# A change to a kernel

A Trainium2 kernel in raw Bass. Each change is traced through the code before it is run; then its result is given, and at the end why.

## The inputs

The reference program's inputs, by name, type and shape:

~~~text
x: float32 [8, 128, 512]
itok_B_0_7: int32 [8]
condB_codebook: float32 [8]
itok_B_2_6: int32 [8]
itok_B_3_7: int32 [8]
L0_cond_W: float32 [512, 512]
L0_cond_Wr: float32 [8, 512]
L0_cond_A: float32 [8, 16, 512]
L0_cond_B: float32 [8, 512, 16]
L1_cond_weight: float32 [512, 512]
L1_cond_scale_log: float32 [512, 4, 1]
L1_cond_lora_A: float32 [64, 512]
L1_cond_lora_B: float32 [512, 64]
L2_cond_W_gate: float32 [1376, 512]
L2_cond_W_up: float32 [1376, 512]
L2_cond_W_down: float32 [512, 1376]
L2_cond_A_gate: float32 [1, 16, 16, 512]
L2_cond_B_gate: float32 [1, 16, 1376, 16]
L2_cond_A_up: float32 [1, 16, 16, 512]
L2_cond_B_up: float32 [1, 16, 1376, 16]
L2_cond_A_down: float32 [1, 16, 16, 1376]
L2_cond_B_down: float32 [1, 16, 512, 16]
L3_cond_A: float32 [8, 512, 16]
L3_cond_B: float32 [8, 16, 512]
~~~

## The kernel

This version passes the check below. Parts that the changes do not touch are left out, as marked.

~~~python
from contextlib import ExitStack
import concourse.bass as bass
from concourse import mybir
ALU = mybir.AluOpType
ACT = mybir.ActivationFunctionType
AX_X = mybir.AxisListType.X
F32 = mybir.dt.float32
F32R = mybir.dt.float32r
BF16 = mybir.dt.bfloat16
I32 = mybir.dt.int32
P = 128
D = 512
KC = D // P
NB = 8
BT = 128
TOK = NB * BT
H = TOK // 2
HB = NB // 2
E = 8
R = 16
R1 = 64
NCB = 8
F = 1376
NJ = -(-F // P)
FP = NJ * P
AW = E * R + E
G4 = 4
STACKED = 2 * G4 * R
UP_PARTS = 16 * 12
GATE, UP, TDOWN, SPARE, DOWN = 0, 1, 2, 3, 4
def program(nc, t):
    with ExitStack() as ctx:
        cursor = [-(-nc.sbuf_base // 64) * 64]
        def sb(name, shape, dt=F32, at=None):
            n = 4
            for s in shape[1:]:
                n *= s
            off = cursor[0] if at is None else at
            if at is None:
                cursor[0] += -(-n // 64) * 64
            return nc.alloc_sbuf_tensor_at(name, list(shape), dt, offset=off)
        def sem(name):
            return ctx.enter_context(nc.semaphore(name))
        ps = ctx.enter_context(nc.psum_tensor("ps", [P, 8, 512], F32))
        y = sb("y", [P, KC, TOK])
        y_hi = sb("y_hi", [P, KC, TOK], F32R)
        y_lo = sb("y_lo", [P, KC, TOK], F32R)
        aw = sb("aw", [P, KC, AW])
        consts = sb("consts", [P, P + 2 * H + 2 * E + 2])
        ident = consts[:, 0:P]
# ... lines 51 to 54 left out
        masks = P + 2 * E + 2
        up_mask = consts[:, masks:masks + H]
        pair_mask = consts[:, masks + H:masks + 2 * H]
        lang_i = sb("lang_i", [P, NB], I32)
# ... lines 59 to 77 left out
        region = cursor[0]
# ... lines 79 to 91 left out
        KB = 1024
        wgu_hi = sb("wgu_hi", [P, 2, 2, KC, P], F32R, at=region)
        wgu_lo = sb("wgu_lo", [P, 2, 2, KC, P], F32R, at=region + 8 * KB)
        wd_hi = sb("wd_hi", [P, 2, D], F32R, at=region + 16 * KB)
        wd_lo = sb("wd_lo", [P, 2, D], F32R, at=region + 20 * KB)
        bl = sb("bl", [P, 2, 2, 2, P], F32R, at=region + 24 * KB)
        ad = sb("ad", [P, 2, HB, G4, R], F32R, at=region + 28 * KB)
        act_hi = sb("act_hi", [P, 2, H], F32R, at=region2 + 16 * KB)
        act_lo = sb("act_lo", [P, 2, H], F32R, at=region2 + 20 * KB)
        act = sb("act", [P, 2, H], at=region2 + 24 * KB)
        silu_g = sb("silu_g", [P, 2, H], at=region2 + 28 * KB)
        tg = sb("tg", [P, 2, H], F32R, at=region2)
        tu = sb("tu", [P, 2, H], F32R, at=region2 + 4 * KB)
        td = sb("td", [P, H], F32R, at=region2 + 8 * KB)
# ... lines 106 to 112 left out
        ag = sb("ag", [P, 4, KC, 2, 2, 2, R], F32R)
# ... lines 114 to 116 left out
        a3r = sb("a3r", [P, 2, D])
        a3 = sb("a3", [P, 4, D], F32R)
        b3r = sb("b3r", [P, NB, KC, R])
        b_part = sb("b_part", [P, D])
        b3 = sb("b3", [P, KC, NB, G4, R], F32R, at=early)
        idx = sb("idx", [1, 2 * NB], I32)
        idle = sb("idle", [P, 512], BF16)
        assert cursor[0] <= nc.sbuf_usable_end
        ld_aw, ld_l1, ld_c, ld_masks, ld_cb, ld_slog, ld_lang, ld_w1, ld_w0, ld_b0, ld_idx = (
            sem(n) for n in ("ld_aw", "ld_l1", "ld_c", "ld_masks", "ld_cb", "ld_slog", "ld_lang", "ld_w1", "ld_w0", "ld_b0", "ld_idx"))
        ld_x = [sem("ld_x0"), sem("ld_x1")]
        ld_ag, ld_ad, ld_b3 = sem("ld_ag"), sem("ld_ad"), sem("ld_b3")
        ld_bd, ld_a3 = sem("ld_bd"), sem("ld_a3")
# ... lines 130 to 133 left out
        s_delta, s_hlog, s_l0, s_ght, s_w1t, s_l1 = (
            sem(n) for n in ("s_delta", "s_hlog", "s_l0", "s_ght", "s_w1t", "s_l1"))
        s_ta, s_g, s_u, s_d, s_td, s_dn, s_t3, s_o3 = (
            sem(n) for n in ("s_ta", "s_g", "s_u", "s_d", "s_td", "s_dn", "s_t3", "s_o3"))
        a_dc, a_es, a_exp, a_yh, a_w0, a_b0, a_gh, a_w1t = (
            sem(n) for n in ("a_dc", "a_es", "a_exp", "a_yh", "a_w0", "a_b0", "a_gh", "a_w1t"))
        a_th, a_silu, a_ah, a_wg, a_wd, a_bl = (sem(n) for n in ("a_th", "a_silu", "a_ah", "a_wg", "a_wd", "a_bl"))
        v_chain, v_rs, v_cb, v_dm, v_gate, v_y, v_yl, v_w0, v_gh, v_q, v_w1t = (
            sem(n) for n in ("v_chain", "v_rs", "v_cb", "v_dm", "v_gate", "v_y", "v_yl", "v_w0",
                             "v_gh", "v_q", "v_w1t"))
        v_step, a_step, p_yl, p_b0, v_w, v_idle, a_l1, v_l1 = (sem(n) for n in ("v_step", "a_step", "p_yl", "p_b0", "v_w", "v_idle", "a_l1", "v_l1"))
        v_tm, v_tl, v_act, v_al, v_wg, v_wd, v_ad, v_bl, v_out = (
            sem(n) for n in ("v_tm", "v_tl", "v_act", "v_al", "v_wg", "v_wd", "v_ad", "v_bl", "v_out"))
        p_chain, p_n, p_w, p_ag, p_ad, p_bd, p_a3, p_b3 = (
            sem(n) for n in ("p_chain", "p_n", "p_w", "p_ag", "p_ad", "p_bd", "p_a3", "p_b3"))
        def by_group(v, o):
            return v[:, KC * o:KC * (o + 1)].unsqueeze(2).to_broadcast([P, KC, P])
        def groups(v):
            return v.rearrange("p (g n) -> p g n", g=KC)
        def half(h):
            return slice(h * H, (h + 1) * H)
        y_lo_by = {0: (v_yl, KC), 1: (p_yl, KC), 2: (p_yl, 2 * KC), 3: (p_yl, 3 * KC)}
        y_lo_by.update({v: (v_yl, KC * (v - 2)) for v in range(4, 7)})
        w1_by = ((p_w, 1), (p_w, 2), (v_w, 1), (p_w, 3))
        last_y_lo = ((p_yl, 3 * KC + 1), (v_yl, 4 * KC + 1), (p_yl, 3 * KC + 2), (v_yl, 4 * KC + 2))
        quant_order = [(k, o) for pair in ((0, 1), (2, 3)) for k in range(6, 0, -1) for o in pair]
        def ad_raw(j, h):
            return adr[:, HB * h:HB * (h + 1), bass.ds(j, 1), :].rearrange("p b j r -> p b (j r)")
        block = ctx.enter_context(nc.Block())
        @block.sync
        def _(sp):
            def chunks(ap):
                return ap.rearrange("(c p) n -> p c n", p=P)
            xv, w1v, w0v = chunks(t["x"]), chunks(t["w1"]), chunks(t["w0"])
            def load_x(h):
                for c in range(0, KC, 2):
                    sp.dma_start(y[:, c:c + 2, half(h)], xv[:, c:c + 2, half(h)]).then_inc(ld_x[h], 16)
            sp.dma_start(lora1[:], t["lora1"].rearrange("r (u n) -> r u n", u=2)).then_inc(ld_l1, 16)
            sp.dma_start(cbk[:], t["cb"].partition_broadcast(P)).then_inc(ld_cb, 16)
            sp.dma_start(slog[:].rearrange("p (c g) -> p c g", g=KC), chunks(t["slog"])).then_inc(ld_slog, 16)
            sp.dma_start(aw[:], chunks(t["aw"])).then_inc(ld_aw, 16)
            load_x(0)
            for c in range(0, KC, 2):
                sp.dma_start(w0[:, c:c + 2], w0v[:, c:c + 2]).then_inc(ld_w0, 16)
            sp.dma_start(lang_i[:], t["lang"].partition_broadcast(P)).then_inc(ld_lang, 16)
            sp.dma_start(consts[:, 0:masks], t["consts"][:, 0:masks]).then_inc(ld_c, 16)
            for c in range(0, KC, 2):
                sp.dma_start(w1[:, c:c + 2], w1v[:, c:c + 2]).then_inc(ld_w1, 16)
            load_x(1)
            sp.dma_start(b0[:], t["b0"]).then_inc(ld_b0, 16)
            sp.dma_start(idx[:, 0:NB], t["idx2"]).then_inc(ld_idx, 16)
            sp.dma_start(idx[:, NB:2 * NB], t["idx3"]).then_inc(ld_idx, 16)
            sp.dma_start(consts[:, masks:], t["consts"][:, masks:]).then_inc(ld_masks, 16)
            sp.wait_ge(ld_idx, 32)
            def adapter2(b):
                return sp.value_load(idx[0:1, b:b + 1], min_val=0, max_val=15)
            def adapter3(b):
                return sp.value_load(idx[0:1, NB + b:NB + b + 1], min_val=0, max_val=7)
            def grouped(tile_ap, b2):
                return tile_ap[b2 * G4 * R:(b2 + 1) * G4 * R]
            def repeated(ap):
                r, n = ap.shape
                return ap.unsqueeze(0).to_broadcast([G4, r, n])
            def load_a(b):
                sp.dma_start(agr[:, b], t["agu"][bass.ds(adapter2(b), 1)].rearrange("a p n -> (a p) n")).then_inc(ld_ag, 16)
            def load_ad(b):
                sp.dma_start(adr[:, b], t["ad"][bass.ds(adapter2(b), 1)].rearrange("a p n -> (a p) n")).then_inc(ld_ad, 16)
            def load_b3(b):
                i3 = adapter3(b)
                sp.dma_start(b3r[:, b], t["b3"][bass.ds(i3, 1)].rearrange("a p n -> (a p) n")).then_inc(ld_b3, 16)
            def load_bd_a3(h):
                if h == 1:
                    sp.wait_ge(p_bd, 2)
                    sp.wait_ge(p_a3, 2)
                for b in range(HB):
                    i2 = adapter2(HB * h + b)
                    i3 = adapter3(HB * h + b)
                    sp.dma_start(grouped(bdr[:, b // 2], b % 2),
                                 repeated(t["bd"][bass.ds(i2, 1)].rearrange("a r n -> (a r) n"))).then_inc(ld_bd, 16)
                    sp.dma_start(grouped(a3r[:, b // 2], b % 2),
                                 repeated(t["a3"][bass.ds(i3, 1)].rearrange("a r n -> (a r) n"))).then_inc(ld_a3, 16)
            def load_wgu(j, q, s, h):
                if not (isinstance(q, int) and q == 0):
                    sp.wait_ge(a_wg, 2 * q + s - 1)
                    sp.wait_ge(v_wg, 2 * q + s - 1)
                    sp.wait_ge(v_bl, 2 * q + s - 1)
                sp.dma_start(wgu[:, s], t["wgu"][bass.ds(j, 1)].rearrange("j p n -> (j p) n")).then_inc(ld_wgu[s], 16)
                for b in range(HB):
                    src = t["bgu"][bass.ds(bl_idx[HB * h + b], 1), bass.ds(j, 1)].rearrange("a j r n -> (a j r) n")
                    sp.dma_start(grouped(blr[:, s, b // 2].rearrange("p u f -> p (u f)"), b % 2),
                                 repeated(src)).then_inc(ld_bl[s], 16)
            def load_wd(j, q, s):
                if not (isinstance(q, int) and q == 0):
                    sp.wait_ge(a_wd, 2 * q + s - 1)
                    sp.wait_ge(v_wd, 2 * q + s - 1)
                sp.dma_start(wd[:, s], t["wd"][bass.ds(j, 1)].rearrange("j p n -> (j p) n")).then_inc(ld_wd[s], 16)
            def stack_up(h):
                sp.wait_ge(a_th, h + 1)
                sp.wait_ge(v_tl, h + 1)
                for u, dst in enumerate((tg, tu)):
                    for b in range(2):
                        to, row = b * G4 * R, (u * 2 + b) * 2 * R
                        for src, rows, at_ in ((t_hi, 2 * R, 0), (t_hi, R, 2 * R), (t_lo, R, 3 * R)):
                            sp.dma_start(dst[to + at_:to + at_ + rows, h].bitcast(F32),
                                            src[row:row + rows].bitcast(F32)).then_inc(ld_t, 16)
# ... lines 239 to 274 left out
                    load_wd(j, n // 2, n % 2)
                    if h == 0:
                        load_wgu(j - 9, (n + 2) // 2, n % 2, 1)
            ov = t["out"].rearrange("(c p) n -> p c n", p=P)
            for h in range(2):
                for c in range(KC):
                    sp.wait_ge(v_out, KC * h + c + 1)
                    sp.dma_start(ov[:, c, half(h)], y[:, c, half(h)]).then_inc(st_out, 16)
            sp.wait_ge(st_out, 16 * 2 * KC)
        @block.tensor
        def _(pe):
            def three(out, w_hi, w_lo, r_hi, r_lo, start, stop):
                nc.tensor.matmul(out, w_hi, r_hi, start=start, stop=False, skip_group_check=True)
                nc.tensor.matmul(out, w_hi, r_lo, start=False, stop=False, skip_group_check=True)
                return nc.tensor.matmul(out, w_lo, r_hi, start=False, stop=stop, skip_group_check=True)
            def y_ready(group):
                pe.wait_ge(a_yh, KC * (group + 1))
                pe.wait_ge(*y_lo_by[group])
            def keep_warm(bank, n):
                for _ in range(n):
                    nc.tensor.matmul(ps[:, bank], idle[:, 0:P], idle[:], start=True, stop=True)
            pe.wait_ge(v_idle, 1)
            keep_warm(7, 13)
            pe.wait_ge(a_l1, 1)
            pe.wait_ge(v_l1, 1)
            for o in range(KC):
                three(ps[:, o], lora1_hi[:, 0, o * P:(o + 1) * P], lora1_lo[:, 0, o * P:(o + 1) * P],
                      lora1_hi[:, 1], lora1_lo[:, 1], True, True).then_inc(s_delta, 1)
            def router(h):
                pe.wait_ge(ld_x[h], 32)
                for b in range(HB * h, HB * (h + 1)):
                    out = ps[:, 4 + b // 2, (b % 2) * AW:(b % 2 + 1) * AW]
                    for c in range(KC):
                        last = nc.tensor.matmul(out, y[:, c, b * BT:(b + 1) * BT], aw[:, c],
                                                start=(c == 0), stop=(c == KC - 1))
                    if b % 2:
                        last.then_inc(s_hlog, 1)
            pe.wait_ge(ld_aw, 16)
            router(0)
            def l0_base(h, o):
                for c in range(KC):
                    if h == 0 and o == 0:
                        pe.wait_ge(a_w0, c + 1)
                        pe.wait_ge(v_w0, c + 1)
                    three(ps[:, 4 * h + o], w0_hi[:, c, o * P:(o + 1) * P], w0_lo[:, c, o * P:(o + 1) * P],
                          y_hi[:, c, half(h)], y_lo[:, c, half(h)], c == 0, False)
            def l0_lora(h):
                pe.wait_ge(a_b0, 1)
                pe.wait_ge(p_b0, 1)
                pe.wait_ge(a_gh, h + 1)
                pe.wait_ge(v_gh, h + 1)
                for o in range(KC):
                    three(ps[:, 4 * h + o], b0_hi[:, o * P:(o + 1) * P], b0_lo[:, o * P:(o + 1) * P],
                          gh_hi[:, half(h)], gh_lo[:, half(h)], False, True).then_inc(s_l0, 1)
# ... lines 329 to 348 left out
            def w1_transpose(o):
                pe.wait_ge(v_y, o + 1)
                pe.wait_ge(*w1_by[o])
                for c in range(KC):
                    last = nc.tensor.transpose(ps[:, o, c * P:(c + 1) * P], w1q[:, o, c * P:(c + 1) * P], ident)
                last.then_inc(s_w1t, 1)
            w1_transpose(0)
            l0_base(1, 1)
            w1_transpose(1)
            l0_lora(1)
            def l1(h, o):
                pe.wait_ge(a_w1t, o + 1)
                pe.wait_ge(v_w1t, o + 1)
                for c in range(KC):
                    last = three(ps[:, 4 * h + o], w1t_hi[:, o, c], w1t_lo[:, o, c],
                                 y_hi[:, c, half(h)], y_lo[:, c, half(h)], c == 0, c == KC - 1)
                last.then_inc(s_l1, 1)
            def t_up(h):
                y_ready(4 + h)
                pe.wait_ge(p_ag, h + 1)
                for p in range(2):
                    out = ps[:, SPARE, p * 2 * BT:(p + 1) * 2 * BT]
                    cols = slice(h * H + p * 2 * BT, h * H + (p + 1) * 2 * BT)
                    for c in range(KC):
                        w = ag[:, 2 * h + p, c].rearrange("p u b s r -> p (u b s r)")
                        nc.tensor.matmul(out, w, y_hi[:, c, cols], start=(c == 0), stop=False, skip_group_check=True)
                        last = nc.tensor.matmul(out, w, y_lo[:, c, cols], start=False, stop=(c == KC - 1), skip_group_check=True)
                last.then_inc(s_ta, 1)
            y_ready(2)
            l1(0, 0)
            l1(0, 1)
            w1_transpose(2)
            w1_transpose(3)
# ... lines 382 to 388 left out
            l1(1, 3)
            def gate_or_up(which, bank, s, h, done):
                for c in range(KC):
                    three(ps[:, bank], wgu_hi[:, s, which, c], wgu_lo[:, s, which, c],
                          y_hi[:, c, half(h)], y_lo[:, c, half(h)], c == 0, False)
                pe.wait_ge(ld_t, UP_PARTS * (h + 1))
                tt = tg if which == 0 else tu
                for p in range(2):
                    last = nc.tensor.matmul(ps[:, bank, p * 2 * BT:(p + 1) * 2 * BT], bl[:, s, p, which],
                                            tt[:, h, p * 2 * BT:(p + 1) * 2 * BT], start=False, stop=(p == 1),
                                            skip_group_check=True)
                last.then_inc(done, 1)
            def gate(q, s, h, first=False):
                n = 2 * q + s
                pe.wait_ge(a_wg, n + 1)
                pe.wait_ge(v_wg, n + 1)
                pe.wait_ge(v_bl, n + 1)
                if not first:
                    pe.wait_ge(a_silu, n)
                gate_or_up(0, GATE, s, h, s_g)
            def up(q, s, h, first=False):
                if not first:
                    pe.wait_ge(v_act, 2 * q + s)
                gate_or_up(1, UP, s, h, s_u)
            def t_down(q, s, first):
                n = 2 * q + s
                pe.wait_ge(a_ah, n + 1)
                pe.wait_ge(v_al, n + 1)
                pe.wait_ge(p_ad, n + 1)
                pe.wait_ge(v_ad, n + 1)
                for p in range(2):
                    cols = slice(p * 2 * BT, (p + 1) * 2 * BT)
                    out = ps[:, TDOWN, cols]
                    w = ad[:, s, 2 * p:2 * p + 2].rearrange("p b g r -> p (b g r)")
                    nc.tensor.matmul(out, w, act_hi[:, s, cols], start=(first and p == 0), stop=False,
                                     skip_group_check=True)
                    last = nc.tensor.matmul(out, w, act_lo[:, s, cols], start=False, stop=False,
                                            skip_group_check=True)
                return last
            def down(q, s, first=False):
                n = 2 * q + s
                pe.wait_ge(a_wd, n + 1)
                pe.wait_ge(v_wd, n + 1)
                for o in range(KC):
                    last = three(ps[:, DOWN + o], wd_hi[:, s, o * P:(o + 1) * P], wd_lo[:, s, o * P:(o + 1) * P],
                                 act_hi[:, s], act_lo[:, s], first, False)
                last.then_inc(s_d, 1)
            def down_lora(h):
                pe.wait_ge(p_bd, 2 * (h + 1))
                pe.wait_ge(v_tl, 3 + 2 * h)
                for o in range(KC):
                    for p in range(2):
                        cols = slice(p * 2 * BT, (p + 1) * 2 * BT)
                        last = nc.tensor.matmul(ps[:, DOWN + o, cols], bd[:, 2 * h + p, o * P:(o + 1) * P], td[:, cols],
                                                start=False, stop=(p == 1), skip_group_check=True)
                    last.then_inc(s_dn, 1)
            def t_three(h):
                pe.wait_ge(p_b3, h + 1)
                if h == 0:
                    y_ready(6)
                for c in range(KC):
                    for part, y_part in enumerate((y_hi, y_lo)):
                        if h == 1 and part == 0:
                            pe.wait_ge(a_yh, KC * 7 + c + 1)
                        if h == 1 and part == 1:
                            by, n = last_y_lo[c]
                            pe.wait_ge(by, n)
                        for p in range(2):
                            w = b3[:, c, HB * h + 2 * p:HB * h + 2 * p + 2].rearrange("p b g r -> p (b g r)")
                            cols = slice(h * H + p * 2 * BT, h * H + (p + 1) * 2 * BT)
                            last = nc.tensor.matmul(ps[:, SPARE, p * 2 * BT:(p + 1) * 2 * BT], w, y_part[:, c, cols],
                                                    start=(c == 0 and part == 0 and p == 0), stop=(c == KC - 1 and part == 1),
                                                    skip_group_check=True)
                last.then_inc(s_t3, 1)
            def out_three(h, o, bank):
                if h == 0 and o > 0:
                    pe.wait_ge(v_out, o)
                pe.wait_ge(p_a3, 2 * (h + 1))
                pe.wait_ge(v_tl, 4 + 2 * h)
                for p in range(2):
                    cols = slice(p * 2 * BT, (p + 1) * 2 * BT)
                    last = nc.tensor.matmul(ps[:, bank, cols], a3[:, 2 * h + p, o * P:(o + 1) * P], td[:, cols],
                                            start=(p == 0), stop=True, skip_group_check=True)
                last.then_inc(s_o3, 1)
            for h in range(2):
                n0 = NJ * h
                def at(j):
                    return (n0 + j) // 2, (n0 + j) % 2
                y_ready(4 + h)
# ... lines 478 to 481 left out
                if h == 0:
                    pe.wait_ge(v_tm, 1)
                    t_up(1)
                gate(*at(1), h)
                up(*at(1), h)
                if h == 1:
                    t_three(0)
                pe.wait_ge(v_y, KC * (4 if h == 0 else 5))
                if h == 1:
                    pe.wait_ge(v_tm, 3)
# ... lines 492 to 511 left out
                        down(q + i, s)
                if h == 1:
                    out_three(0, 3, SPARE)
                t_down(*at(NJ - 1), False).then_inc(s_td, 1)
                down(*at(NJ - 1))
            down_lora(1)
            keep_warm(GATE, 6)
            pe.wait_ge(v_out, KC)
            t_three(1)
            keep_warm(GATE, 8)
            pe.wait_ge(v_tm, 6)
            for o in range(KC):
                out_three(1, o, (GATE, UP, TDOWN, SPARE)[o])
        @block.scalar
        def _(act_e):
            def cast(out, in_):
                return nc.scalar.activation(out, in_, ACT.Copy)
            def split_y(h, c):
                return cast(y_hi[:, c, half(h)], y[:, c, half(h)]).then_inc(a_yh, 1)
            def result_hi(layer, h):
                if layer < 2:
                    act_e.wait_ge((s_l0, s_l1)[layer], KC * (h + 1))
                for c in range(KC):
                    act_e.wait_ge(v_y, KC * (2 * layer + h) + c + 1)
                    split_y(h, c)
            def quant_add(events):
                for k, o in events:
                    act_e.wait_ge(v_step, quant_order.index((k, o)) + 1)
                    nc.scalar.activation(w1q[:, o], w1q[:, o], ACT.Identity, bias=step[:, k - 1:k]).then_inc(a_step, 1)
            act_e.wait_ge(ld_l1, 16)
            cast(lora1_hi[:], lora1[:]).then_inc(a_l1, 1)
            act_e.wait_ge(ld_slog, 16)
            nc.scalar.activation(scale[:], slog[:], ACT.Exp).then_inc(a_es, 1)
# ... lines 545 to 571 left out
            def w1t_split(o):
                act_e.wait_ge(s_w1t, o + 1)
                cast(w1t_hi[:, o].rearrange("p c n -> p (c n)"), ps[:, o]).then_inc(a_w1t, 1)
# ... lines 575 to 581 left out
            def split_wgu(q, s):
                n = 2 * q + s
                if not (isinstance(q, int) and q == 0):
                    act_e.wait_ge(s_u, n - 1)
                act_e.wait_ge(ld_wgu[s], 16 * (q + 1))
                cast(wgu_hi[:, s].rearrange("p u c f -> p (u c f)"),
                     wgu[:, s].rearrange("p u c f -> p (u c f)")).then_inc(a_wg, 1)
                act_e.wait_ge(ld_bl[s], 16 * HB * (q + 1))
                cast(bl[:, s].rearrange("p a u f -> p (a u f)"),
                     blr[:, s].rearrange("p a u f -> p (a u f)")).then_inc(a_bl, 1)
            def split_wd(q, s):
                n = 2 * q + s
                if not (isinstance(q, int) and q == 0):
                    act_e.wait_ge(s_d, n - 1)
                act_e.wait_ge(ld_wd[s], 16 * (q + 1))
                cast(wd_hi[:, s], wd[:, s]).then_inc(a_wd, 1)
            act_e.wait_ge(s_l0, 2 * KC)
            split_wgu(0, 0)
            result_hi(1, 0)
            def silu(q, s):
                n = 2 * q + s
                act_e.wait_ge(s_g, n + 1)
                if not (isinstance(q, int) and q == 0):
                    act_e.wait_ge(v_act, n - 1)
                nc.scalar.activation(silu_g[:, s], ps[:, GATE], ACT.Silu).then_inc(a_silu, 1)
            def act_split(q, s):
                n = 2 * q + s
                act_e.wait_ge(v_act, n + 1)
                if not (isinstance(q, int) and q == 0):
                    act_e.wait_ge(s_d, n - 1)
                cast(act_hi[:, s], act[:, s]).then_inc(a_ah, 1)
            def ranks_hi(k):
                act_e.wait_ge(v_tm, k)
                cast(t_hi[:], tm[:]).then_inc(a_th, 1)
            ranks_hi(1)
            split_wgu(0, 1)
            result_hi(1, 1)
            for h in range(2):
                n0 = NJ * h
                def at(j):
                    return (n0 + j) // 2, (n0 + j) % 2
                split_wd(*at(0))
# ... lines 624 to 627 left out
                if h == 0:
                    act_e.wait_ge(ld_t, UP_PARTS)
                    ranks_hi(2)
                split_wgu(*at(2))
# ... lines 632 to 651 left out
                    act_split(*at(j))
                    if h == 0:
                        split_wgu(*at(j + 2))
                if h == 0:
                    act_e.wait_ge(ld_t, 2 * UP_PARTS)
                ranks_hi(3 + 2 * h)
            result_hi(2, 1)
            ranks_hi(6)
        @block.vector
        def _(dve):
            count = [0]
            def link(ins):
                count[0] += 1
                ins.then_inc(v_chain, 1)
                dve.wait_ge(v_chain, count[0])
            TT, TS = nc.vector.tensor_tensor, nc.vector.tensor_scalar
            def lo_of(out, whole, hi):
                return TT(out, whole, hi.bitcast(F32), ALU.subtract)
            def y_lo_of(group, h, c):
                dve.wait_ge(a_yh, KC * group + c + 1)
                lo_of(y_lo[:, c, half(h)], y[:, c, half(h)], y_hi[:, c, half(h)]).then_inc(v_yl, 1)
            nc.vector.memset(idle[:], 0.0).then_inc(v_idle, 1)
            dve.wait_ge(a_l1, 1)
            lo_of(lora1_lo[:], lora1[:], lora1_hi[:]).then_inc(v_l1, 1)
            dve.wait_ge(ld_cb, 16)
            link(TS(c_abs, cbk[:], -1.0, None, ALU.mult))
# ... lines 678 to 696 left out
            def router_bias():
                dve.wait_ge(ld_lang, 16)
                link(nc.vector.tensor_copy(lang_f[:], lang_i[:]))
                dve.wait_ge(ld_c, 16)
                link(TT(bias[:], lang_f[:].unsqueeze(2).to_broadcast([P, NB, E]),
                        e_iota.unsqueeze(1).to_broadcast([P, NB, E]), ALU.is_equal))
                link(TS(bias[:], bias[:], 5.0, None, ALU.mult))
# ... lines 704 to 721 left out
            def wide(v):
                return v.unsqueeze(2).to_broadcast([P, NB, E])
# ... lines 724 to 737 left out
            def quant_product(k, o):
                n, q = w1n[:, o], w1q[:, o]
                if k == 6:
                    if o != 1:
                        dve.wait_ge(p_n, (1, None, 2, 3)[o])
                    ins = TS(q, n, u[:, 6:7], step[:, 6:7], ALU.is_gt, ALU.mult)
                else:
                    dve.wait_ge(a_step, quant_order.index((k + 1, o)) + 1)
                    ins = nc.vector.scalar_tensor_tensor(q, n, u[:, k:k + 1], q, ALU.is_gt, ALU.mult)
                if (k, o) in quant_order:
                    ins.then_inc(v_step, 1)
                return ins
            def quant_last(o):
                return nc.vector.scalar_tensor_tensor(w1q[:, o], w1q[:, o], c_n[:, 0:1], w1n[:, o],
                                                      ALU.add, ALU.subtract)
            def gh_split(h):
                dve.wait_ge(a_gh, h + 1)
                lo_of(gh_lo[:, half(h)], ps[:, 4 + h], gh_hi[:, half(h)]).then_inc(v_gh, 1)
            for c in range(KC):
                y_lo_of(0, 0, c)
            router_bias()
            dve.wait_ge(v_rs, 1)
            for c in range(KC):
                dve.wait_ge(a_w0, c + 1)
                lo_of(w0_lo[:, c], w0[:, c], w0_hi[:, c]).then_inc(v_w0, 1)
            dve.wait_ge(ld_w1, 32)
            dve.wait_ge(a_dc, 2)
# ... lines 765 to 788 left out
            def add_result(done, h, c, bank):
                dve.wait_ge(done, KC * h + c + 1)
                return TT(y[:, c, half(h)], y[:, c, half(h)], ps[:, bank], ALU.add)
            def w1t_split(o):
                dve.wait_ge(a_w1t, o + 1)
                lo_of(w1t_lo[:, o].rearrange("p c n -> p (c n)"), ps[:, o],
                      w1t_hi[:, o].rearrange("p c n -> p (c n)")).then_inc(v_w1t, 1)
# ... lines 796 to 817 left out
            def split_wgu(q, s):
                dve.wait_ge(a_wg, 2 * q + s + 1)
                lo_of(wgu_lo[:, s].rearrange("p u c f -> p (u c f)"), wgu[:, s].rearrange("p u c f -> p (u c f)"),
                      wgu_hi[:, s].rearrange("p u c f -> p (u c f)")).then_inc(v_wg, 1)
                dve.wait_ge(a_bl, 2 * q + s + 1)
                whole = bl[:, s].rearrange("p a u f -> p (a u f)")
                nc.vector.scalar_tensor_tensor(whole, whole.bitcast(F32), minus_b_lo,
                                               blr[:, s].rearrange("p a u f -> p (a u f)"),
                                               ALU.mult, ALU.add).then_inc(v_bl, 1)
            def split_wd(q, s):
                dve.wait_ge(a_wd, 2 * q + s + 1)
                lo_of(wd_lo[:, s], wd[:, s], wd_hi[:, s]).then_inc(v_wd, 1)
            def split_ad(q, s, j, h):
                dve.wait_ge(p_ad, 2 * q + s + 1)
                TT(ad[:, s, :, 1], ad_raw(j, h), ad[:, s, :, 0].bitcast(F32), ALU.subtract).then_inc(v_ad, 1)
            def act_up(q, s):
                n = 2 * q + s
                dve.wait_ge(s_u, n + 1)
                dve.wait_ge(a_silu, n + 1)
                if not (isinstance(q, int) and q == 0):
                    dve.wait_ge(a_ah, n - 1)
                    dve.wait_ge(v_al, n - 1)
                TT(act[:, s], silu_g[:, s], ps[:, UP], ALU.mult).then_inc(v_act, 1)
            def act_split(q, s):
                dve.wait_ge(a_ah, 2 * q + s + 1)
                dve.wait_ge(v_act, 2 * q + s + 1)
                lo_of(act_lo[:, s], act[:, s], act_hi[:, s]).then_inc(v_al, 1)
            def ranks_up(h):
                dve.wait_ge(s_ta, h + 1)
                TT(tm[:], ps[:, SPARE], up_mask, ALU.mult).then_inc(v_tm, 1)
                dve.wait_ge(a_th, h + 1)
                lo_of(t_lo[:], tm[:], t_hi[:]).then_inc(v_tl, 1)
            def ranks_stacked(k, done, count_, bank, factor):
                dve.wait_ge(done, count_)
                nc.vector.scalar_tensor_tensor(tm[:], ps[:, bank], factor, pair_mask, ALU.mult, ALU.mult).then_inc(v_tm, 1)
                dve.wait_ge(a_th, k)
                nc.vector.scalar_tensor_tensor(td[:], t_hi[:].bitcast(F32), minus_t_lo, tm[:],
                                               ALU.mult, ALU.add).then_inc(v_tl, 1)
            for c in range(KC):
                add_result(s_l1, 0, c, c).then_inc(v_y, 1)
                if c:
                    y_lo_of(4, 0, c - 1)
            y_lo_of(4, 0, KC - 1)
            add_result(s_l1, 1, 0, 4).then_inc(v_y, 1)
            dve.wait_ge(ld_masks, 16)
            ranks_up(0)
            split_wgu(0, 0)
            add_result(s_l1, 1, 1, 5).then_inc(v_y, 1)
            split_wgu(0, 1)
            add_result(s_l1, 1, 2, 6).then_inc(v_y, 1)
            add_result(s_l1, 1, 3, 7).then_inc(v_y, 1)
            for c in range(KC):
                y_lo_of(5, 1, c)
            def out_result(h, c, bank):
                add_result(s_o3, h, c, bank).then_inc(v_out, 1)
            for h in range(2):
                n0 = NJ * h
                def at(j):
                    return (n0 + j) // 2, (n0 + j) % 2
# ... lines 877 to 921 left out
                    if h == 0:
                        split_wgu(*at(j + 2))
                if h == 1:
                    out_result(0, 3, SPARE)
                ranks_stacked(3 + 2 * h, s_td, h + 1, TDOWN, 1.0)
            for c in range(KC):
                add_result(s_dn, 1, c, DOWN + c).then_inc(v_y, 1)
            y_lo_of(7, 1, 1)
            y_lo_of(7, 1, 3)
            ranks_stacked(6, s_t3, 2, SPARE, 2.0)
            for c in range(KC):
                out_result(1, c, (GATE, UP, TDOWN, SPARE)[c])
        @block.gpsimd
        def _(pool):
            count = [0]
            def link(ins):
                count[0] += 1
                ins.then_inc(p_chain, 1)
                pool.wait_ge(p_chain, count[0])
            TT, copy = nc.gpsimd.tensor_tensor, nc.gpsimd.tensor_copy
            pool.wait_ge(ld_w1, 32)
            for o in (0, 2, 3):
# ... lines 944 to 947 left out
                TT(groups(w1n[:, o]), groups(w1n[:, o]), by_group(rscale, o), ALU.mult).then_inc(p_n, 1)
            def y_lo_of(version, h, c):
                pool.wait_ge(a_yh, KC * version + c + 1)
                TT(y_lo[:, c, half(h)], y[:, c, half(h)], y_hi[:, c, half(h)].bitcast(F32),
                   ALU.subtract).then_inc(p_yl, 1)
            def y_lo_half(version, h):
                for c in range(KC):
                    y_lo_of(version, h, c)
# ... lines 956 to 966 left out
            def split(pairs, done):
                for hi, lo, raw in pairs:
                    last = copy(hi, raw)
                link(last)
                for hi, lo, raw in pairs:
                    last = TT(lo, raw, hi.bitcast(F32), ALU.subtract)
                last.then_inc(done, 1)
            def split_ag(h):
                pool.wait_ge(ld_ag, 16 * NB)
                split([(ag[:, b // 2, :, :, b % 2, 0], ag[:, b // 2, :, :, b % 2, 1], agr[:, b])
                       for b in range(HB * h, HB * (h + 1))], p_ag)
            def split_b3(h):
                for b in range(HB * h, HB * (h + 1)):
                    raw = b3r[:, b]
                    for g in (2, 3):
                        copy(b3[:, :, b, g], raw)
                    link(copy(b3[:, :, b, 0], raw))
                    last = TT(b3[:, :, b, 1], raw, b3[:, :, b, 0].bitcast(F32), ALU.subtract)
                last.then_inc(p_b3, 1)
            def stack_b(h, p, dst, raw, ld, done):
                pool.wait_ge(ld, 16 * HB * (h + 1))
                out = dst[:, 2 * h + p]
                link(copy(out, raw[:, p]))
                link(nc.gpsimd.tensor_scalar(b_part[:], out.bitcast(F32), minus_b_lo, None, ALU.mult))
                TT(out, raw[:, p], b_part[:], ALU.add).then_inc(done, 1)
                pool.wait_ge(done, 2 * h + p + 1)
            def split_ad(q, s, j, h):
                pool.wait_ge(ld_ad, 16 * NB)
                if not (isinstance(q, int) and q == 0):
                    pool.wait_ge(s_d, 2 * q + s - 1)
                copy(ad[:, s, :, 0], ad_raw(j, h))
                copy(ad[:, s, :, 2], ad_raw(j, h))
                copy(ad[:, s, :, 3], ad_raw(j, h)).then_inc(p_ad, 1)
# ... lines 1000 to 1005 left out
                def at(j):
                    return (n0 + j) // 2, (n0 + j) % 2
# ... lines 1008 to 1026 left out
                            pool.wait_ge(s_l0, 2 * KC)
                        split_b3(j - 3)
                with pool.Fori(0, 2) as i:
                    for k in range(2):
                        q, s = at(7 + k)
                        split_ad(q + i, s, 7 + k + 2 * i, h)
            y_lo_of(7, 1, 0)
            y_lo_of(7, 1, 2)
def kernel(**inputs):
    import numpy as np
    import concourse.bacc as bacc
    from concourse import mybir as mb
    from concourse.bass_utils import run_bass_kernel_spmd as run
    a = {k: np.asarray(v) for k, v in inputs.items()}
    def pad_f(m, axis):
        width = [(0, 0)] * m.ndim
        width[axis] = (0, FP - F)
        return np.pad(m, width)
    def gate_up(wg, wu):
        w = np.stack([pad_f(wg, 0), pad_f(wu, 0)])
        return w.reshape(2, NJ, P, KC, P).transpose(1, 4, 0, 3, 2).reshape(NJ, P, 2 * KC * P)
    row, col = np.arange(P)[:, None], np.arange(H)[None]
    consts = np.concatenate([
        np.eye(P), np.arange(E) + 0 * row, E - np.arange(E) + 0 * row, -1.0 * (row // R % G4 == 2),
        -1.0 * (row // R % G4 == 3), 0.5 * (row // (2 * R) % 2 == col // BT % 2),
        0.5 * (row // (G4 * R) == col // BT % 2)], axis=1).astype(np.float32)
    na = a["L2_cond_A_gate"].shape[1]
    ag = np.stack([a["L2_cond_A_gate"][0], a["L2_cond_A_up"][0]])
    bg = np.stack([pad_f(a["L2_cond_B_gate"][0], 1), pad_f(a["L2_cond_B_up"][0], 1)])
    adn = pad_f(a["L2_cond_A_down"][0], 2)
    arrays = {
        "x": a["x"].reshape(TOK, D).T,
        "aw": np.concatenate([a["L0_cond_A"].reshape(E * R, D), a["L0_cond_Wr"]]).T,
        "w0": a["L0_cond_W"].T,
        "b0": a["L0_cond_B"].transpose(0, 2, 1).reshape(E * R, D),
        "w1": a["L1_cond_weight"],
        "slog": a["L1_cond_scale_log"].reshape(D, KC),
        "lora1": np.concatenate([a["L1_cond_lora_B"].T, a["L1_cond_lora_A"]], axis=1),
        "cb": a["condB_codebook"],
        "lang": a["itok_B_0_7"],
        "idx2": a["itok_B_2_6"].reshape(1, NB),
        "idx3": a["itok_B_3_7"].reshape(1, NB),
        "wgu": gate_up(a["L2_cond_W_gate"], a["L2_cond_W_up"]),
        "wd": pad_f(a["L2_cond_W_down"], 1).T.reshape(NJ, P, D),
        "agu": ag.reshape(2, na, R, KC, P).transpose(1, 4, 3, 0, 2).reshape(na, P, KC * 2 * R),
        "bgu": bg.reshape(2, na, NJ, P, R).transpose(1, 2, 4, 0, 3).reshape(na, NJ, R, 2 * P),
        "ad": adn.reshape(na, R, NJ, P).transpose(0, 3, 2, 1).reshape(na, P, NJ * R),
        "bd": a["L2_cond_B_down"][0].transpose(0, 2, 1),
        "a3": a["L3_cond_A"].transpose(0, 2, 1),
        "b3": a["L3_cond_B"].reshape(-1, R, KC, P).transpose(0, 3, 2, 1).reshape(-1, P, KC * R),
        "consts": consts,
    }
    nc = bacc.Bacc("TRN2", target_bir_lowering=False, num_devices=1)
    feeds, aps = {}, {}
    for name, v in arrays.items():
        v = np.ascontiguousarray(v)
        feeds[name + "_dram"] = v
        aps[name] = nc.dram_tensor(name + "_dram", v.shape, mb.dt.from_np(v.dtype), kind="ExternalInput").ap()
    aps["out"] = nc.dram_tensor("out_dram", (D, TOK), mb.dt.float32, kind="ExternalOutput").ap()
    program(nc, aps)
    r = run(nc, [feeds], core_ids=[0])
    return np.ascontiguousarray(r.results[0]["out_dram"].T).reshape(NB, BT, D)
~~~

## The check

Each version is built for the chip and then run in the instruction-level simulator with its race detector on. The run must end, and the outputs must be finite and agree with the reference within bounds. A version can fail by a data race, a semaphore race, a deadlock, NaN or inf, wrong values, a read of memory that it has not written, or a refusal by the build. The simulator fills memory that was never written with NaN and refuses most reads of bytes that still belong to an earlier tile.

## Change 1, to the kernel above

~~~diff
--- before.py
+++ after.py
@@ -96,6 +96,8 @@
         wd_lo = sb("wd_lo", [P, 2, D], F32R, at=region + 20 * KB)
         bl = sb("bl", [P, 2, 2, 2, P], F32R, at=region + 24 * KB)
         ad = sb("ad", [P, 2, HB, G4, R], F32R, at=region + 28 * KB)
+        dn_hi = sb("dn_hi", [P, KC, H], F32R, at=region)
+        dn_lo = sb("dn_lo", [P, KC, H], F32R, at=region + 8 * KB)
         act_hi = sb("act_hi", [P, 2, H], F32R, at=region2 + 16 * KB)
         act_lo = sb("act_lo", [P, 2, H], F32R, at=region2 + 20 * KB)
         act = sb("act", [P, 2, H], at=region2 + 24 * KB)
@@ -120,6 +122,7 @@
         b_part = sb("b_part", [P, D])
         b3 = sb("b3", [P, KC, NB, G4, R], F32R, at=early)
         idx = sb("idx", [1, 2 * NB], I32)
+        ident_r = sb("ident_r", [P, P], F32R)
         idle = sb("idle", [P, 512], BF16)
         assert cursor[0] <= nc.sbuf_usable_end
         ld_aw, ld_l1, ld_c, ld_masks, ld_cb, ld_slog, ld_lang, ld_w1, ld_w0, ld_b0, ld_idx = (
@@ -141,7 +144,8 @@
         v_chain, v_rs, v_cb, v_dm, v_gate, v_y, v_yl, v_w0, v_gh, v_q, v_w1t = (
             sem(n) for n in ("v_chain", "v_rs", "v_cb", "v_dm", "v_gate", "v_y", "v_yl", "v_w0",
                              "v_gh", "v_q", "v_w1t"))
-        v_step, a_step, p_yl, p_b0, v_w, v_idle, a_l1, v_l1 = (sem(n) for n in ("v_step", "a_step", "p_yl", "p_b0", "v_w", "v_idle", "a_l1", "v_l1"))
+        v_step, a_step, p_yl, p_b0, v_w, v_idle, a_l1, v_l1, a_ident, a_dn, v_dn, a_out = (sem(n) for n in ("v_step", "a_step", "p_yl", "p_b0", "v_w", "v_idle", "a_l1", "v_l1",
+                                                      "a_ident", "a_dn", "v_dn", "a_out"))
         v_tm, v_tl, v_act, v_al, v_wg, v_wd, v_ad, v_bl, v_out = (
             sem(n) for n in ("v_tm", "v_tl", "v_act", "v_al", "v_wg", "v_wd", "v_ad", "v_bl", "v_out"))
         p_chain, p_n, p_w, p_ag, p_ad, p_bd, p_a3, p_b3 = (
@@ -155,7 +159,6 @@
         y_lo_by = {0: (v_yl, KC), 1: (p_yl, KC), 2: (p_yl, 2 * KC), 3: (p_yl, 3 * KC)}
         y_lo_by.update({v: (v_yl, KC * (v - 2)) for v in range(4, 7)})
         w1_by = ((p_w, 1), (p_w, 2), (v_w, 1), (p_w, 3))
-        last_y_lo = ((p_yl, 3 * KC + 1), (v_yl, 4 * KC + 1), (p_yl, 3 * KC + 2), (v_yl, 4 * KC + 2))
         quant_order = [(k, o) for pair in ((0, 1), (2, 3)) for k in range(6, 0, -1) for o in pair]
         def ad_raw(j, h):
             return adr[:, HB * h:HB * (h + 1), bass.ds(j, 1), :].rearrange("p b j r -> p b (j r)")
@@ -172,11 +175,11 @@
             sp.dma_start(cbk[:], t["cb"].partition_broadcast(P)).then_inc(ld_cb, 16)
             sp.dma_start(slog[:].rearrange("p (c g) -> p c g", g=KC), chunks(t["slog"])).then_inc(ld_slog, 16)
             sp.dma_start(aw[:], chunks(t["aw"])).then_inc(ld_aw, 16)
+            sp.dma_start(lang_i[:], t["lang"].partition_broadcast(P)).then_inc(ld_lang, 16)
+            sp.dma_start(consts[:, 0:masks], t["consts"][:, 0:masks]).then_inc(ld_c, 16)
             load_x(0)
             for c in range(0, KC, 2):
                 sp.dma_start(w0[:, c:c + 2], w0v[:, c:c + 2]).then_inc(ld_w0, 16)
-            sp.dma_start(lang_i[:], t["lang"].partition_broadcast(P)).then_inc(ld_lang, 16)
-            sp.dma_start(consts[:, 0:masks], t["consts"][:, 0:masks]).then_inc(ld_c, 16)
             for c in range(0, KC, 2):
                 sp.dma_start(w1[:, c:c + 2], w1v[:, c:c + 2]).then_inc(ld_w1, 16)
             load_x(1)
@@ -278,7 +281,10 @@
             ov = t["out"].rearrange("(c p) n -> p c n", p=P)
             for h in range(2):
                 for c in range(KC):
-                    sp.wait_ge(v_out, KC * h + c + 1)
+                    if h == 1 and c % 2 == 0:
+                        sp.wait_ge(a_out, c // 2 + 1)
+                    else:
+                        sp.wait_ge(v_out, c + 1 if h == 0 else KC + c // 2 + 1)
                     sp.dma_start(ov[:, c, half(h)], y[:, c, half(h)]).then_inc(st_out, 16)
             sp.wait_ge(st_out, 16 * 2 * KC)
         @block.tensor
@@ -364,15 +370,22 @@
                                  y_hi[:, c, half(h)], y_lo[:, c, half(h)], c == 0, c == KC - 1)
                 last.then_inc(s_l1, 1)
             def t_up(h):
-                y_ready(4 + h)
                 pe.wait_ge(p_ag, h + 1)
-                for p in range(2):
-                    out = ps[:, SPARE, p * 2 * BT:(p + 1) * 2 * BT]
-                    cols = slice(h * H + p * 2 * BT, h * H + (p + 1) * 2 * BT)
-                    for c in range(KC):
-                        w = ag[:, 2 * h + p, c].rearrange("p u b s r -> p (u b s r)")
-                        nc.tensor.matmul(out, w, y_hi[:, c, cols], start=(c == 0), stop=False, skip_group_check=True)
-                        last = nc.tensor.matmul(out, w, y_lo[:, c, cols], start=False, stop=(c == KC - 1), skip_group_check=True)
+                if h == 0:
+                    pe.wait_ge(v_y, KC * 3)
+                lo_by, lo_count = y_lo_by[4 + h]
+                for c in range(KC):
+                    for part, y_part in enumerate((y_hi, y_lo)):
+                        if part == 0:
+                            pe.wait_ge(a_yh, KC * (4 + h) + c + 1)
+                        else:
+                            pe.wait_ge(lo_by, lo_count - KC + c + 1)
+                        for p in range(2):
+                            w = ag[:, 2 * h + p, c].rearrange("p u b s r -> p (u b s r)")
+                            cols = slice(h * H + p * 2 * BT, h * H + (p + 1) * 2 * BT)
+                            last = nc.tensor.matmul(ps[:, SPARE, p * 2 * BT:(p + 1) * 2 * BT], w, y_part[:, c, cols],
+                                                    start=(c == 0 and part == 0 and p == 0), stop=(c == KC - 1 and part == 1),
+                                                    skip_group_check=True)
                 last.then_inc(s_ta, 1)
             y_ready(2)
             l1(0, 0)
@@ -442,24 +455,43 @@
                         last = nc.tensor.matmul(ps[:, DOWN + o, cols], bd[:, 2 * h + p, o * P:(o + 1) * P], td[:, cols],
                                                 start=False, stop=(p == 1), skip_group_check=True)
                     last.then_inc(s_dn, 1)
+            def b3_product(h, c, hi, lo, start, stop):
+                for part, v in enumerate((hi, lo)):
+                    for p in range(2):
+                        w = b3[:, c, HB * h + 2 * p:HB * h + 2 * p + 2].rearrange("p b g r -> p (b g r)")
+                        last = nc.tensor.matmul(ps[:, SPARE, p * 2 * BT:(p + 1) * 2 * BT], w,
+                                                v[:, p * 2 * BT:(p + 1) * 2 * BT],
+                                                start=(start and part == 0 and p == 0), stop=(stop and part == 1),
+                                                skip_group_check=True)
+                return last
             def t_three(h):
                 pe.wait_ge(p_b3, h + 1)
-                if h == 0:
-                    y_ready(6)
+                y_ready(6)
                 for c in range(KC):
-                    for part, y_part in enumerate((y_hi, y_lo)):
-                        if h == 1 and part == 0:
-                            pe.wait_ge(a_yh, KC * 7 + c + 1)
-                        if h == 1 and part == 1:
-                            by, n = last_y_lo[c]
-                            pe.wait_ge(by, n)
-                        for p in range(2):
-                            w = b3[:, c, HB * h + 2 * p:HB * h + 2 * p + 2].rearrange("p b g r -> p (b g r)")
-                            cols = slice(h * H + p * 2 * BT, h * H + (p + 1) * 2 * BT)
-                            last = nc.tensor.matmul(ps[:, SPARE, p * 2 * BT:(p + 1) * 2 * BT], w, y_part[:, c, cols],
-                                                    start=(c == 0 and part == 0 and p == 0), stop=(c == KC - 1 and part == 1),
-                                                    skip_group_check=True)
+                    last = b3_product(h, c, y_hi[:, c, half(h)], y_lo[:, c, half(h)], c == 0, c == KC - 1)
                 last.then_inc(s_t3, 1)
+            def last_results():
+                banks = (GATE, UP, TDOWN, DOWN)
+                def add(o, hi, lo, start):
+                    nc.tensor.matmul(ps[:, banks[o]], ident_r[:], hi, start=start, stop=False, skip_group_check=True)
+                    nc.tensor.matmul(ps[:, banks[o]], ident_r[:], lo, start=False, stop=False, skip_group_check=True)
+                pe.wait_ge(p_b3, 2)
+                pe.wait_ge(v_out, KC)
+                for c in range(KC):
+                    b3_product(1, c, y_hi[:, c, half(1)], y_lo[:, c, half(1)], c == 0, False)
+                pe.wait_ge(a_ident, 1)
+                for o in range(3):
+                    add(o, y_hi[:, o, half(1)], y_lo[:, o, half(1)], True)
+                for c in range(KC):
+                    pe.wait_ge(a_dn, c + 1)
+                    pe.wait_ge(v_dn, c + 1)
+                    last = b3_product(1, c, dn_hi[:, c], dn_lo[:, c], False, c == KC - 1)
+                last.then_inc(s_t3, 1)
+                add(3, y_hi[:, 3, half(1)], y_lo[:, 3, half(1)], True)
+                for o in range(KC):
+                    add(o, dn_hi[:, o], dn_lo[:, o], False)
+                for o in range(KC):
+                    out_three(1, o, banks[o])
             def out_three(h, o, bank):
                 if h == 0 and o > 0:
                     pe.wait_ge(v_out, o)
@@ -468,7 +500,7 @@
                 for p in range(2):
                     cols = slice(p * 2 * BT, (p + 1) * 2 * BT)
                     last = nc.tensor.matmul(ps[:, bank, cols], a3[:, 2 * h + p, o * P:(o + 1) * P], td[:, cols],
-                                            start=(p == 0), stop=True, skip_group_check=True)
+                                            start=(h == 0 and p == 0), stop=True, skip_group_check=True)
                 last.then_inc(s_o3, 1)
             for h in range(2):
                 n0 = NJ * h
@@ -515,13 +547,7 @@
                 t_down(*at(NJ - 1), False).then_inc(s_td, 1)
                 down(*at(NJ - 1))
             down_lora(1)
-            keep_warm(GATE, 6)
-            pe.wait_ge(v_out, KC)
-            t_three(1)
-            keep_warm(GATE, 8)
-            pe.wait_ge(v_tm, 6)
-            for o in range(KC):
-                out_three(1, o, (GATE, UP, TDOWN, SPARE)[o])
+            last_results()
         @block.scalar
         def _(act_e):
             def cast(out, in_):
@@ -595,6 +621,7 @@
                     act_e.wait_ge(s_d, n - 1)
                 act_e.wait_ge(ld_wd[s], 16 * (q + 1))
                 cast(wd_hi[:, s], wd[:, s]).then_inc(a_wd, 1)
+            act_e.wait_ge(ld_c, 16)
             act_e.wait_ge(s_l0, 2 * KC)
             split_wgu(0, 0)
             result_hi(1, 0)
@@ -614,6 +641,7 @@
                 act_e.wait_ge(v_tm, k)
                 cast(t_hi[:], tm[:]).then_inc(a_th, 1)
             ranks_hi(1)
+            cast(ident_r[:], ident).then_inc(a_ident, 1)
             split_wgu(0, 1)
             result_hi(1, 1)
             for h in range(2):
@@ -655,8 +683,13 @@
                 if h == 0:
                     act_e.wait_ge(ld_t, 2 * UP_PARTS)
                 ranks_hi(3 + 2 * h)
-            result_hi(2, 1)
+            for c in range(KC):
+                act_e.wait_ge(s_dn, KC + c + 1)
+                cast(dn_hi[:, c], ps[:, DOWN + c]).then_inc(a_dn, 1)
             ranks_hi(6)
+            for o, bank in ((0, GATE), (2, TDOWN)):
+                act_e.wait_ge(s_o3, KC + o + 1)
+                cast(y[:, o, half(1)], ps[:, bank]).then_inc(a_out, 1)
         @block.vector
         def _(dve):
             count = [0]
@@ -753,9 +786,9 @@
             def gh_split(h):
                 dve.wait_ge(a_gh, h + 1)
                 lo_of(gh_lo[:, half(h)], ps[:, 4 + h], gh_hi[:, half(h)]).then_inc(v_gh, 1)
+            router_bias()
             for c in range(KC):
                 y_lo_of(0, 0, c)
-            router_bias()
             dve.wait_ge(v_rs, 1)
             for c in range(KC):
                 dve.wait_ge(a_w0, c + 1)
@@ -855,9 +888,8 @@
                                                ALU.mult, ALU.add).then_inc(v_tl, 1)
             for c in range(KC):
                 add_result(s_l1, 0, c, c).then_inc(v_y, 1)
-                if c:
-                    y_lo_of(4, 0, c - 1)
-            y_lo_of(4, 0, KC - 1)
+            for c in range(KC):
+                y_lo_of(4, 0, c)
             add_result(s_l1, 1, 0, 4).then_inc(v_y, 1)
             dve.wait_ge(ld_masks, 16)
             ranks_up(0)
@@ -925,12 +957,12 @@
                     out_result(0, 3, SPARE)
                 ranks_stacked(3 + 2 * h, s_td, h + 1, TDOWN, 1.0)
             for c in range(KC):
-                add_result(s_dn, 1, c, DOWN + c).then_inc(v_y, 1)
-            y_lo_of(7, 1, 1)
-            y_lo_of(7, 1, 3)
+                dve.wait_ge(a_dn, c + 1)
+                lo_of(dn_lo[:, c], ps[:, DOWN + c], dn_hi[:, c]).then_inc(v_dn, 1)
             ranks_stacked(6, s_t3, 2, SPARE, 2.0)
-            for c in range(KC):
-                out_result(1, c, (GATE, UP, TDOWN, SPARE)[c])
+            for o, bank in ((1, UP), (3, DOWN)):
+                dve.wait_ge(s_o3, KC + o + 1)
+                nc.vector.tensor_copy(y[:, o, half(1)], ps[:, bank]).then_inc(v_out, 1)
         @block.gpsimd
         def _(pool):
             count = [0]
@@ -1030,8 +1062,6 @@
                     for k in range(2):
                         q, s = at(7 + k)
                         split_ad(q + i, s, 7 + k + 2 * i, h)
-            y_lo_of(7, 1, 0)
-            y_lo_of(7, 1, 2)
 def kernel(**inputs):
     import numpy as np
     import concourse.bacc as bacc
~~~

### Trace

1. Hunks in order.
   - `dn_hi` and `dn_lo` [P, KC, H] F32R are laid at `region` and `region + 8 * KB`. `ident_r` is a new 512-byte tile.
   - Semaphores `a_ident`, `a_dn`, `v_dn`, `a_out` are added, and `last_y_lo` goes.
   - sync: the `lang_i` and `consts` loads move ahead of `load_x(0)`. Half 1 output waits are split between `a_out` and `v_out`.
   - tensor: `t_up` is re-looped with per-chunk waits and one start. `b3_product` and `last_results` are new. `out_three` starts only when h == 0. The tail with `keep_warm` goes.
   - scalar: a `ld_c` wait, the `ident_r` cast, `dn_hi` casts in place of `result_hi(2, 1)`, and copies of banks GATE and TDOWN into y.
   - vector: `router_bias` moves up, the `y_lo_of(4)` calls follow all the adds, `dn_lo` is new, and UP and DOWN are copied into y.
   - gpsimd: two version-7 `y_lo_of` calls go.

2. Overlay bytes. `dn_hi` takes 4·512·4 = 8192 bytes, as does `wgu_hi` (2·2·4·128·4). So `dn_hi` covers exactly `wgu_hi` and `dn_lo` exactly `wgu_lo`. `wd_hi` at +16 KB, still read by the last `down`, is untouched. Could `b3` at `early` share these bytes? `early` is not printed, but `split_b3` fills b3 while the gate and up products still use `wgu_hi`, so both are live together already.

3. Is `wgu_hi` still read when `dn_hi` is written? Scalar waits `s_dn >= KC + c + 1`, first 5. `down_lora(0)` gives 1 to 4, so 5 comes from `down_lora(1)`, after the last `up`. The Trainium skill's TensorE page states that matmuls complete in program order. Vector's read of `wgu_hi` in `split_wgu` raised `v_wg`, which `gate` waited for. Vector writes `dn_lo` after `a_dn`, so the same chain covers `wgu_lo`. The overlay is ordered.

4. PSUM of the down results. Scalar reads bank 4+c after s_dn 5+c while PE fills the next bank. Vector waits `a_dn >= c + 1`, so scalar has left bank 4+c before vector reads it, and scalar is then at most on a later bank. No two engines meet in one bank. `lo_of(dn_lo[:, c], ps[:, DOWN + c], dn_hi[:, c])` has one PSUM input and an SBUF output, legal on vector.

5. `last_results` first writes SPARE (3). Its last reader is `out_result(0, 3, SPARE)`, which raises v_out to 4, and `pe.wait_ge(v_out, KC)` stays. GATE (0): the final `silu` precedes the final `a_ah` on scalar, and the last `t_down` waited for that. UP (1): the final `act_up` raised `v_act`, which scalar's `act_split` awaited before `a_ah`. TDOWN (2): `ranks_stacked(5, ...)` read it before `v_tl` 5, awaited in `down_lora(1)`. The removed `pe.wait_ge(v_tm, 6)` protected SPARE from `out_three(1, 3)`; that product now goes to DOWN.

6. Bank 4 as DOWN: `add(3, ..., True)` stands after the c loop, whose waits reach a_dn 4 and v_dn 4. Both readers of bank 4 finished at value 1.

7. Accumulation flags. Bank 3 gets start only at c = 0, part 0, p = 0. That clears the whole bank's bits, so p = 1's first write overwrites clear columns and later ones add. The dn products at c = 0..3 use start False, so they add. Banks 0, 1, 2 start with `y_hi`, then y_lo, dn_hi, dn_lo and a3 add; bank 4 likewise. `out_three` with h = 1 has start False for both p. Every start covers all 512 columns, so no stale bit is met. `t_up` takes the same single-start shape as bank 3.

8. Values. Formerly y became y + down, then B3 was applied, and A3's result was added. Now SPARE holds B3·(y_hi + y_lo + dn_hi + dn_lo), and the output banks hold y + dn + A3·td. Is half 1 of y_hi and y_lo still the layer-1 result? Group 5 wrote it, and group 7's overwrites in `result_hi(2, 1)` and four `y_lo_of(7, ...)` calls are all gone. `ident_r` holds ones and zeros, exact in float32r, and each hi/lo split leaves only a tiny residue. The factor 2.0 and `pair_mask` are unchanged.

9. `t_up` waits. Vector's v_yl runs 1-4 for group 0, 5-8 for group 4, 9-12 for group 5. For h = 0, `lo_count - KC + c + 1` is 5..8, for h = 1 it is 9..12. The hi waits are a_yh 17..20 and 21..24. Bank 3 was read by `add_result(s_l1, 0, 3, 3)`, which raises v_y to 12, exactly `KC * 3`. For t_up(1), `v_tm` 1 covers the SPARE read. Could the v_y wait deadlock? The old `y_ready(4)` also needed all four adds, so `l1(0, 3)` already precedes the call.

10. Vector reordering at layer 1. `y_lo_of(4, 0, c)` waits a_yh 17+c, and `result_hi(1, 0)` waits s_l1 4, so all readers of the old y_lo are done. Adds 0..3 need only s_l1 1..4 and no y_lo of version 4. No cycle forms, and counts stay in order.

11. `router_bias` early: it reads `lang_i` and `e_iota` after `ld_lang` and `ld_c`, whose DMAs now go out sooner. `y_lo_of(0, ...)` has no link, so v_chain numbering holds. The printed part needs nothing from the tensor engine; the rest of that block and the router_gates and router_top2 parts are left out.

12. `ident_r`: scalar waits ld_c 16 before the cast, and the only DMA on `ld_c` covers columns 0:masks, ident included. PE waits `a_ident` 1 before its first use. Both matmul operands are F32R.

13. td and tm for k = 6. Vector waits s_t3 2, reached after down_lora(1), so td's PE readers are done. `tm`'s reader on scalar, a_th 5, was awaited, and vector's own read of `tm` raised v_tl 5, seen through PE. Scalar's `t_hi` cast waits v_tm 6, and vector's previous read of t_hi precedes that on the same engine with v_tl 5 seen through PE. `out_three(1, o)` waits v_tl 6.

14. Final copies. s_o3 is 4 after half 0; scalar waits 5 and 7, vector 6 and 8, for banks 0, 2 and 1, 4. The banks are distinct and PE has left each. Earlier readers of y half 1 raised a_yh 24 and v_yl 12, both awaited by PE. SP waits a_out 1, v_out 5, a_out 2, v_out 6 for c = 0..3. Each semaphore has one raising engine.

15. Cycle check at the tail: scalar runs a_th 5, then a_dn, then waits v_tm 6. Vector runs v_tl 5, v_dn, then waits s_t3 2. PE needs v_tl 5, then a_dn and v_dn 4, then raises s_t3. Every need lies behind an earlier step. Removed v_y values above 20 have no printed waiter. Growth is 512 bytes, and the total cannot be formed.

16. No fault emerges. The riskiest new access is `dn_hi` over `wgu_hi`, closed by `act_e.wait_ge(s_dn, KC + c + 1)`; next is bank DOWN's restart, closed by `pe.wait_ge(v_dn, c + 1)`. The forecast is a pass, with residual doubt in the omitted router lines and the unformed space total.

Verdict before the run: it passes the check (chance of passing: 88 in 100).

### Result

The version passed the check.

## Why change 1 passed

A near version failed with a data race:

~~~text
PsumBankConflict: PSUM bank conflict (core 0): PE WRITE(ps) and the earlier DVE READ(ps) both use PSUM bank 3, partitions 0-31, and nothing orders them: the earlier instruction is DVE instruction #110 and engine PE is only synchronized with DVE instructions through #107.
Prior Instruction I-3058 : DVE TensorTensor wait:S[s_l1]>=4 out=[dt.float32@y_49_set+3072:[[4096, 128], [1, 512]]] in=[dt.float32@y_49_set+3072:[[4096, 128], [1, 512]], dt.float32@ps_set+1536:[[4096, 128], [1, 512]]] op=AluOpType.add  update:S[v_y]++1
[cut]
~~~

From that version to this one (the hunks that bear on the fault; 13 others are left out):

~~~diff
--- before.py
+++ after.py
@@ -366,4 +372,6 @@
             def t_up(h):
                 pe.wait_ge(p_ag, h + 1)
+                if h == 0:
+                    pe.wait_ge(v_y, KC * 3)
                 lo_by, lo_count = y_lo_by[4 + h]
                 for c in range(KC):
~~~

The fragile place is the first product of `t_up(0)`. It writes PSUM bank 3 (SPARE), which also held the result of `l1(0, 3)`. Vector reads that result in `add_result(s_l1, 0, c, c)` for c = 3 and raises `v_y` to 12.

The old `y_ready(4)` waited for `a_yh` 20, which needs all four adds. The new loop starts on `a_yh` 17. Scalar raises that after `v_y` 9, the add of chunk 0 alone. The `v_yl` 5 wait would cover the other adds, since vector issues them first, but it stands after the two `y_hi` products of c = 0.

The near version had this loop without `if h == 0: pe.wait_ge(v_y, KC * 3)`. Its message names the DVE add waiting `S[s_l1]>=4`, instruction #110, bank 3, with PE synchronized only through #107. The near version's vector code is not printed; if its four adds are consecutive, as in the passing version, #110 being chunk 3 makes #107 the add of chunk 0. The PE instruction is cut from the message; the first `y_hi` product is likely. The passing version waits for 12 first.

The deciding rule is that two engines may not use one bank and quadrant unordered. The message shows it, and the Trainium skill's PSUM page states that the chip raises an error for an actual overlap. The tail is ordered by its own waits, those on `a_dn`, `v_dn` and `s_o3` among them. The pass settles nothing about the chip.

The trace in hindsight. The forecast was right. Step 9 decided it: it names the bank 3 reader, its `v_y` value of 12, and the equal wait `KC * 3`, and it tests that wait for deadlock. The trace did name another place, `dn_hi` over `wgu_hi`, as the riskiest; that is ordered too, by `s_dn` 5, but the near run shows bank 3 to be where one missing line fails. Step 2 reasons about `early`, whose address is not printed, and step 11 leaves the rest of the router lines open. The result settles both doubts in the simulator, and the build settles the space total that step 15 could not form.

To carry over. When one whole-group wait is split into per-chunk waits, check whether the old wait also protected the output PSUM bank from its last reader, and recount which reads the first smaller wait still covers.
